# A change to a kernel

A Trainium2 kernel in raw Bass. Each change is traced through the code before it is run; then its result is given, and at the end why.

## The inputs

From the reference program:

~~~python
kernel_name = 'mk_conv_preact_d2_conv_nchw32_r2_99e93e'
_drawn_inputs = setup_inputs
def setup_inputs(seed: int=0):
    np.random.seed(seed)
    _w = jnp.asarray
    def _rec_inputs():
        import jax
        import jax.numpy as jnp
        _gk = jax.random.key(seed)
        x = -0.000125 + 0.9999 * jax.random.normal(jax.random.fold_in(_gk, 1), (16, 32, 128, 128), jnp.float32)
        return x
    x = _rec_inputs()
    def _L0_conv_setup():
        import jax, jax.numpy as jnp
        import numpy as np
        STRIDE = 1
        PADDING = 1
        key = jax.random.key(seed)
        k1, k2 = jax.random.split(key)
        x = jax.random.normal(k1, (16, 32, 128, 128), dtype=jnp.float32)
        weight = jax.random.normal(k2, (32, 32, 3, 3), dtype=jnp.float32) * 0.05
        threshold = jnp.array([0.04], dtype=jnp.float32)
        return {'x': x, 'weight': weight, 'threshold': threshold}
    _L0_conv_all = _L0_conv_setup()
    _L0_conv_in = {k: v for k, v in _L0_conv_all.items() if k in ('weight', 'threshold')}
    del _L0_conv_all
    def _L1_conv_setup():
        import jax, jax.numpy as jnp
        import numpy as np
        BS, CIN, COUT, H, W, K = (16, 32, 32, 112, 112, 5)
        key = jax.random.key(seed)
        k1, k2 = jax.random.split(key)
        img = jax.random.normal(k1, (BS, CIN, H, W), dtype=jnp.float32)
        kernel = jax.random.uniform(k2, (COUT, CIN, K, K), dtype=jnp.float32, minval=-0.1, maxval=0.1)
        bias = jnp.zeros((COUT,), dtype=jnp.float32)
        return {'img': img, 'kernel': kernel, 'bias': bias}
    _L1_conv_all = _L1_conv_setup()
    _L1_conv_in = {k: v for k, v in _L1_conv_all.items() if k in ('kernel', 'bias')}
    del _L1_conv_all
    return {'x': x, 'L0_conv_weight': _L0_conv_in['weight'], 'L0_conv_threshold': _L0_conv_in['threshold'], 'L1_conv_kernel': _L1_conv_in['kernel'], 'L1_conv_bias': _L1_conv_in['bias']}
def setup_inputs(seed=0):
    import zlib
    import numpy as np
    out = dict(_drawn_inputs(seed))
    spreads = {'L1_conv_bias': (0.0, 0.1)}
    factors = {}
    for name, (base, spread) in spreads.items():
        noise = np.random.default_rng([zlib.crc32(name.encode()), seed]).standard_normal(out[name].shape)
        drawn = base * np.exp(spread * noise) if base else spread * noise
        out[name] = jnp.asarray(drawn.astype(out[name].dtype))
    for name, factor in factors.items():
        out[name] = (out[name] * factor).astype(out[name].dtype)
    return out
~~~

## The kernel

This version passes the check below. Lines that stand in the diff are not repeated here, as marked.

~~~python
from contextlib import ExitStack
import concourse.bass as bass
import concourse.mybir as mybir
F32 = mybir.dt.float32
F16 = mybir.dt.float16
U32 = mybir.dt.uint32
ALU = mybir.AluOpType
ACT = mybir.ActivationFunctionType
AX = mybir.AxisListType
C = 32
Q = 4
P = Q * C
K3, K5 = 3, 5
GROUP = 2
EPS = 1e-5
SLOTS = 8
BANKS = 4
B_MEAN, B_VAR, B_SETUP = 4, 5, 6
PIX = 2.0 ** 7
LOW = 2.0 ** 11
WTOP = 2.0 ** 14
class Image:
    def __init__(self, k, c):
        self.k, self.c = k, c
    def __add__(self, d):
        return Image(self.k, self.c + d)
    def number(self):
        return self.c if isinstance(self.k, int) and self.k == 0 else 2 * self.k + self.c
    def buffer(self):
# ... lines 30 to 41 stand in the diff
        def sem(name):
            return ctx.enter_context(nc.semaphore(name))
        x_odd = sbuf("x_odd", [P, NJ + 1, W])
        x_even = sbuf("x_even", [P, 2, NJ, W])
        mid = sbuf("mid", [P, 2, NJ, W])
        conv_out = sbuf("conv_out", [P, BANKS, JS, W])
        a_hi = sbuf("a_hi", [P, NJ + 1, PITCH], F16)
        a_lo = sbuf("a_lo", [P, NJ + 1, PITCH], F16)
        b_hi = sbuf("b_hi", [P, NJ, PITCH], F16)
# ... lines 51 to 56 stand in the diff
        bn = sbuf("bn", [P, 2, SLOTS, 6])
        mv = sbuf("mv", [P, 2, 2])
        gmean = sbuf("gmean", [P, 2])
        spread = sbuf("spread", [P, 2])
        gvar = sbuf("gvar", [P, 2])
        root = sbuf("root", [P, 2])
        rinv = sbuf("rinv", [P, 2])
        newton = sbuf("newton", [P, 2])
        gscale = sbuf("gscale", [P, 2])
        zrow = sbuf("zrow", [C, W])
        carrier = sbuf("carrier", [P, 2])
        w3 = sbuf("w3", [P, C, T3])
        w5 = sbuf("w5", [P, C, T5])
        w3n = sbuf("w3n", [P, C, T3])
        parts3 = [sbuf(f"w3_{n}", [P, C, T3], F16) for n in ("hi", "his", "lo")]
        parts5 = [sbuf(f"w5_{n}", [P, C, T5], F16) for n in ("hi", "his", "lo")]
        thr = sbuf("thr", [P, 1])
        bias = sbuf("bias", [P, 1])
        ones = sbuf("ones", [P, P])
        score = sbuf("score", [P, T3])
        mask = sbuf("mask", [P, T3])
        mask0 = sbuf("mask0", [P, T3])
        small = sbuf("small", [P, 8])
        bound = sbuf("bound", [P, 2])
        power = sbuf("power", [P, 2])
        wfac = sbuf("wfac", [P, 2])
# ... lines 83 to 89 stand in the diff
        wchain = sem("wchain")
        ones_set = sem("ones_set")
        zeroed = sem("zeroed")
        w_summed = sem("w_summed")
        w3_split = sem("w3_split")
        w5_split = sem("w5_split")
        s3_set = sem("s3_set")
        placed = sem("placed")
        odd_in = sem("odd_in")
        even_in = [sem("even_in0"), sem("even_in1")]
        stored = [sem("stored0"), sem("stored1")]
        c1_done = sem("c1_done")
        c1_read = sem("c1_read")
        c2_done = sem("c2_done")
        c2_read = sem("c2_read")
        out_added = sem("out_added")
        bn_x = sem("bn_x")
        bn_mid = sem("bn_mid")
        stat_ready = sem("stat_ready")
        mean_mixed = sem("mean_mixed")
        spread_ready = sem("spread_ready")
        var_mixed = sem("var_mixed")
        var_ready = sem("var_ready")
        root_ready = sem("root_ready")
        gstep = sem("gstep")
# ... lines 115 to 133 stand in the diff
            turn(Image(0, -1), first=True)
# ... lines 135 to 143 stand in the diff
            return image.rearrange("c (j q) w -> q c j w", q=Q)[r]
# ... lines 145 to 157 stand in the diff
                                      rows(x[im.number()], q)).then_inc(even_in[im.buffer()], 16)
            def load_odd(im):
                for q in range(Q):
# ... lines 161 to 174 stand in the diff
                        load_even(i + 2)
                if inner or last or end:
                    o = i + -1
                    for s in range(0, SLOTS, 2):
                        sp.wait_ge(out_added, SLOTS * o.number() + s + 2)
                        for q in range(Q):
                            nc.sync.dma_start(
# ... lines 182 to 198 stand in the diff
        def _(pool):
            nc.gpsimd.memset(zrow[:, :], 0.0)
# ... lines 201 to 214 stand in the diff
            copies = [0]
            def place(dst, src):
                nc.gpsimd.tensor_copy(dst, src).then_inc(placed, 1)
                copies[0] += 1
# ... lines 219 to 240 stand in the diff
                    m = mid[:, o.buffer(), s * JS:(s + 1) * JS, :]
                    nc.gpsimd.tensor_tensor(m, m, conv_out[:, s % BANKS, :, :], ALU.add).then_inc(out_added, 1)
            with pool.Fori(0, N // 2) as k:
                turn(Image(k, 0))
                turn(Image(k, 1))
        @block.scalar
        def _(act):
            def high(which, j, i):
                if which == 1:
                    n = i + 1
                    act.wait_ge(norm1, ITEMS1 * n.number() + j + 1)
                    if j < 4:
                        src = x_odd[:, j * RUN1:(j + 1) * RUN1, :]
                        dst = a_hi[:, j * RUN1:(j + 1) * RUN1, 2:2 + W]
                    else:
# ... lines 256 to 270 stand in the diff
                        nc.scalar.activation(conv_out[:, s % BANKS, :, :],
                                             psum[:, s % BANKS, :].rearrange("p (j w) -> p j w", j=JS),
                                             ACT.Identity, bias=bias[:, 0:1], scale=unscale[:, 1:2]).then_inc(c2_read, 1)
                    if end:
                        continue
                    if s == 2:
                        act.wait_ge(var_ready, i.number() + 2)
                        c0, c1 = (0, 1) if first else (1, 2) if last else (0, 2)
# ... lines 279 to 340 stand in the diff
                        v = x_odd[:, j * RUN1:(j + 1) * RUN1, :]
                        m, s = gmean[:, 0:1], gscale[:, 0:1]
                    else:
                        v = x_odd[0:C, NJ, :]
                        m, s = gmean[0:C, 0:1], gscale[0:C, 0:1]
# ... lines 346 to 352 stand in the diff
                if which == 1:
                    n = i + 1
                    count = ITEMS1 * n.number() + j + 1
                    dve.wait_ge(hi1, count)
                    if j < 4:
                        part, b0, b1 = slice(0, P), j * RUN1, (j + 1) * RUN1
                    else:
                        part, b0, b1 = slice(0, C), NJ, NJ + 1
# ... lines 361 to 373 stand in the diff
                    nc.vector.scalar_tensor_tensor(m_lo[:, j % 2, :, :], m_hi[:, 1 + j * JS:1 + (j + 1) * JS, 2:2 + W],
                                                   -LOW, norm[:, j % 2, :, :], ALU.mult, ALU.add).then_inc(lo2, 1)
                    dve.wait_ge(lo2, count)
                    for t in range(2):
                        dst = pairs[:, j * JS + t:(j + 1) * JS + t, 1 - t, 2:2 + W]
                        src = slice(2 * C * t, 2 * C * (t + 1))
                        nc.vector.tensor_copy(dst[0:2 * C], m_hi[src, 1 + j * JS:1 + (j + 1) * JS, 2:2 + W])
                        last = nc.vector.tensor_copy(dst[2 * C:P], m_lo[src, j % 2, :, :])
                    last.then_inc(ready2, 1)
# ... lines 383 to 388 stand in the diff
                if not first:
                    if not (isinstance(i.k, int) and i.number() < 2):
                        dve.wait_ge(stored[i.buffer()], 16 * Q * (SLOTS // 2) * i.uses())
                    for s in range(SLOTS):
                        dve.wait_ge(c1_done, SLOTS * i.number() + s + 1)
                        nc.vector.scalar_tensor_tensor(
                            mid[:, i.buffer(), s * JS:(s + 1) * JS, :],
                            psum[:, s % BANKS, :].rearrange("p (j w) -> p j w", j=JS), unscale[:, 0:1],
                            x_even[:, i.buffer(), s * JS:(s + 1) * JS, :], ALU.mult, ALU.add).then_inc(c1_read, 1)
                        if s:
                            stats_mid(s - 1)
# ... lines 400 to 408 stand in the diff
                if not first:
                    dve.wait_ge(bn_mid, SLOTS * (i.number() + 1))
                    nc.vector.memset(carrier[:, 1:2], 0.0)
                    nc.vector.bn_aggr(mv[:, 1, :], bn[:, 1, :, :].rearrange("p s k -> p (s k)")).then_inc(stat_ready, 1)
                dve.wait_ge(stat_ready, 1 if first else 2 * N if last else 2 * i.number() + 3)
                c0, c1 = (0, 1) if first else (1, 2) if last else (0, 2)
                stage = i.number() + 1
                done = [0]
                def step(ins):
                    done[0] += 1
                    ins.then_inc(gstep, 1)
                    dve.wait_ge(gstep, STEPS_G * stage + done[0])
                dve.wait_ge(mean_mixed, stage + 1)
                step(nc.vector.tensor_copy(gmean[:, c0:c1], psum[:, B_MEAN, c0:c1]))
                step(nc.vector.tensor_tensor(spread[:, c0:c1], mv[:, c0:c1, 0], gmean[:, c0:c1], ALU.subtract))
                step(nc.vector.tensor_tensor(spread[:, c0:c1], spread[:, c0:c1], spread[:, c0:c1], ALU.mult))
                nc.vector.tensor_tensor(spread[:, c0:c1], spread[:, c0:c1], mv[:, c0:c1, 1], ALU.add).then_inc(spread_ready, 1)
                dve.wait_ge(var_mixed, stage + 1)
                nc.vector.tensor_scalar(gvar[:, c0:c1], psum[:, B_VAR, c0:c1], EPS, None, ALU.add).then_inc(var_ready, 1)
                dve.wait_ge(root_ready, stage + 1)
                step(nc.vector.reciprocal(rinv[:, c0:c1], root[:, c0:c1]))
                step(nc.vector.tensor_tensor(newton[:, c0:c1], gvar[:, c0:c1], rinv[:, c0:c1], ALU.mult))
                step(nc.vector.tensor_tensor(newton[:, c0:c1], newton[:, c0:c1], rinv[:, c0:c1], ALU.mult))
# ... lines 432 to 448 stand in the diff
            def over_partitions(col, src, n):
                nc.tensor.matmul(psum[:, B_SETUP, col:col + n], ones[:, :], src, start=True, stop=True).then_inc(w_summed, 1)
# ... lines 451 to 462 stand in the diff
                        src = ((a_hi, b_hi), (a_lo, b_lo), (a_hi, b_hi))[p][t]
                        last = nc.tensor.matmul(
                            psum[t * 2 * C:(t + 1) * 2 * C, s % BANKS, :].rearrange("p (j w) -> p j w", j=JS),
                            s3[:, p, dx, :], src[:, s * JS:(s + 1) * JS, 1 + dx:1 + dx + W],
                            start=(m == 0), stop=(m == len(products) - 1))
# ... lines 468 to 483 stand in the diff
                last.then_inc(c2_done, 1)
            def mix_mean(i, c0, c1):
                pe.wait_ge(stat_ready, 2 * N if c0 else 1 if c1 == 1 else 2 * i + 3)
                nc.tensor.matmul(psum[:, B_MEAN, c0:c1], mix[:, :], mv[:, c0:c1, 0], start=True, stop=True).then_inc(mean_mixed, 1)
            def mix_var(i, c0, c1):
                pe.wait_ge(spread_ready, i + 2)
                nc.tensor.matmul(psum[:, B_VAR, c0:c1], mix[:, :], spread[:, c0:c1], start=True, stop=True).then_inc(var_mixed, 1)
            def turn(i, first=False, inner=False, last=False, end=False):
                c0, c1 = (0, 1) if first else (1, 2) if last else (0, 2)
                if not (first or end):
                    for s in range(SLOTS):
                        if s >= BANKS:
                            pe.wait_ge(c1_read, SLOTS * i + s + 1 - BANKS)
                        elif inner and not isinstance(i, int) or last or (isinstance(i, int) and i >= 2):
                            pe.wait_ge(c2_read, SLOTS * (i - 2) + s + 1 + BANKS)
                        conv3(i, s)
                if inner or last or end:
                    for s in range(SLOTS):
                        if s >= BANKS:
                            pe.wait_ge(c2_read, SLOTS * (i - 1) + s + 1 - BANKS)
                        elif end:
                            pe.wait_ge(c2_read, SLOTS * (i - 2) + s + 1 + BANKS)
                        else:
                            pe.wait_ge(c1_read, SLOTS * i + s + 1 + BANKS)
                        conv5(i - 1, s)
                        if s == 0 and not end:
                            mix_mean(i, c0, c1)
                        if s == 1 and not end:
                            mix_var(i, c0, c1)
                else:
                    mix_mean(i, c0, c1)
                    mix_var(i, c0, c1)
# ... lines 516 to 522 stand in the diff
            turn(N - 1, last=True)
            turn(N, end=True)
_INS = ["x", "L0_conv_weight", "L0_conv_threshold", "L1_conv_kernel", "L1_conv_bias"]
def kernel(**inputs):
    import numpy as np
    import concourse.bacc as bacc
    from concourse.bass_utils import run_bass_kernel_spmd as run
    nc = bacc.Bacc("TRN2", target_bir_lowering=False, num_devices=1)
    arrays, args = {}, []
    for name in _INS:
        a = np.ascontiguousarray(inputs[name])
        arrays[name + "_dram"] = a
        args.append(nc.dram_tensor(name + "_dram", a.shape, mybir.dt.from_np(a.dtype), kind="ExternalInput").ap())
    group = (np.arange(P) % C) // GROUP
    mix = (group[:, None] == group[None, :]).astype(np.float32) / (Q * GROUP)
    arrays["mix_dram"] = mix
    args.append(nc.dram_tensor("mix_dram", mix.shape, F32, kind="ExternalInput").ap())
    shape = arrays["x_dram"].shape
    args.append(nc.dram_tensor("out_dram", shape, F32, kind="ExternalOutput").ap())
    two_blocks(nc, *args)
    return run(nc, [arrays], core_ids=[0]).results[0]["out_dram"]
~~~

## The check

Each version is built for the chip and then run in the instruction-level simulator with its race detector on. The run must end, and the outputs must be finite and agree with the reference within bounds. A version can fail by a data race, a semaphore race, a deadlock, NaN or inf, wrong values, a read of memory that it has not written, or a refusal by the build. The simulator fills memory that was never written with NaN and refuses most reads of bytes that still belong to an earlier tile.

## Change 1, to the kernel above

~~~diff
--- before.py
+++ after.py
@@ -30,12 +30,30 @@
         return self.c % 2
     def uses(self):
         return self.k + self.c // 2
+def stationary5():
+    found = []
+    for o in range(2):
+        for d in range(-1, 2):
+            for r in range(2):
+                dy = 2 * d + r - o + K5 // 2
+                if 0 <= dy < K5:
+                    found += [("pair", half + r, d + 1, o, dy, half // 2) for half in (0, 2)]
+                    if d:
+                        found += [("side", 2 * side + r, t, o, dy, side) for t in range(2) if d == 2 * t - 1
+                                  for side in range(2)]
+        for t in range(2):
+            for q in range(Q):
+                dy = q - 2 * t - o + K5 // 2
+                if 0 <= dy < K5:
+                    found.append(("low", q, t, o, dy, 0))
+    return found
 def two_blocks(nc, x, w3_dram, thr_dram, w5_dram, bias_dram, mix_dram, out):
     N, _, H, W = x.shape
     NJ = H // Q
     JS = NJ // SLOTS
     PITCH = W + 4
     T3, T5 = K3 * K3, K5 * K5
+    DX2 = (K5 + 1) // 2
     with ExitStack() as ctx:
         def sbuf(name, shape, dt=F32):
             return ctx.enter_context(nc.sbuf_tensor(name, shape, dt))
@@ -51,6 +69,7 @@
         b_lo = sbuf("b_lo", [P, NJ, PITCH], F16)
         m_hi = sbuf("m_hi", [P, NJ + 2, PITCH], F16)
         pairs = sbuf("pairs", [P, NJ + 1, 2, PITCH], F16)
+        beside = sbuf("beside", [P, NJ + 1, 2, PITCH], F16)
         norm = sbuf("norm", [P, 2, JS, W])
         m_lo = sbuf("m_lo", [P, 2, JS, W], F16)
         mix = sbuf("mix", [P, P])
@@ -83,7 +102,8 @@
         unscale = sbuf("unscale", [P, 2])
         s3 = sbuf("s3", [P, 3, K3, 2 * C], F16)
         s5_pair = sbuf("s5_pair", [P, 3, K5, 2 * C], F16)
-        s5_low = sbuf("s5_low", [P, 2, 2, K5, 2 * C], F16)
+        s5_low = sbuf("s5_low", [P, 2, K5, 2 * C], F16)
+        s5_side = sbuf("s5_side", [P, 2, DX2, 2 * C], F16)
         psum = ctx.enter_context(nc.psum_tensor("psum", [P, 8, 512], F32))
         w_loaded = sem("w_loaded")
         wstep = sem("wstep")
@@ -115,19 +135,23 @@
         pad_set = sem("pad_set")
         norm1 = sem("norm1")
         hi1 = sem("hi1")
+        b_set = sem("b_set")
         lo1 = sem("lo1")
         ready1 = sem("ready1")
         norm2 = sem("norm2")
         hi2 = sem("hi2")
         lo2 = sem("lo2")
         ready2 = sem("ready2")
+        beside2 = sem("beside2")
         RUN1 = NJ // 4
         ITEMS1 = 5
         ITEMS2 = SLOTS
         PLAN = {2: [(1, 0), (2, 0), (2, 1)], 3: [(1, 1), (2, 2)], 4: [(1, 2), (2, 3)],
                 5: [(1, 3), (2, 4)], 6: [(1, 4), (2, 5)], 7: [(2, 6), (2, 7)]}
-        def plan(i_first, i_last):
-            return {s: [t for t in ts if not (t[0] == 2 and i_first) and not (t[0] == 1 and i_last)]
+        def plan(i, first, last):
+            if not first and isinstance(i.k, int) and i.number() == 0:
+                return {2: [(1, j) for j in range(ITEMS1)] + [(2, j) for j in range(ITEMS2)]}
+            return {s: [t for t in ts if not (t[0] == 2 and first) and not (t[0] == 1 and last)]
                     for s, ts in PLAN.items()}
         STEPS_G = 8
         def turns(eng, turn):
@@ -135,9 +159,11 @@
             turn(Image(0, 0))
             turn(Image(0, 1), inner=True)
             turn(Image(0, 2), inner=True)
-            with eng.Fori(0, (N - 4) // 2) as k:
+            with eng.Fori(0, (N - 6) // 2) as k:
                 turn(Image(k, 3), inner=True)
                 turn(Image(k, 4), inner=True)
+            turn(Image(0, N - 3), inner=True)
+            turn(Image(0, N - 2), inner=True)
             turn(Image(0, N - 1), last=True)
             turn(Image(0, N), end=True)
         def rows(image, r):
@@ -145,13 +171,6 @@
         block = ctx.enter_context(nc.Block())
         @block.sync
         def _(sp):
-            for q in range(Q):
-                part = slice(q * C, (q + 1) * C)
-                sp.dma_start(w3[part, :, :], w3_dram.rearrange("o i a b -> i o (a b)")).then_inc(w_loaded, 16)
-                sp.dma_start(w5[part, :, :], w5_dram.rearrange("o i a b -> i o (a b)")).then_inc(w_loaded, 16)
-                sp.dma_start(bias[part, :], bias_dram.rearrange("(o a) -> o a", a=1)).then_inc(w_loaded, 16)
-            sp.dma_start(thr[:, :], thr_dram.rearrange("(a o) -> a o", a=1).to_broadcast([P, 1])).then_inc(w_loaded, 16)
-            sp.dma_start(mix[:, :], mix_dram).then_inc(w_loaded, 16)
             def load_even(im):
                 for q in range(Q):
                     nc.sync.dma_start(x_even[q * C:(q + 1) * C, im.buffer(), :, :],
@@ -161,14 +180,22 @@
                     first = 1 if q == 0 else 0
                     nc.sync.dma_start(x_odd[q * C:(q + 1) * C, first:first + NJ, :],
                                       rows(x[im.number()], (q + 3) % Q)).then_inc(odd_in, 16)
+            load_even(Image(0, 0))
+            for q in range(Q):
+                part = slice(q * C, (q + 1) * C)
+                sp.dma_start(w3[part, :, :], w3_dram.rearrange("o i a b -> i o (a b)")).then_inc(w_loaded, 16)
+                sp.dma_start(w5[part, :, :], w5_dram.rearrange("o i a b -> i o (a b)")).then_inc(w_loaded, 16)
+                sp.dma_start(bias[part, :], bias_dram.rearrange("(o a) -> o a", a=1)).then_inc(w_loaded, 16)
+            sp.dma_start(thr[:, :], thr_dram.rearrange("(a o) -> a o", a=1).to_broadcast([P, 1])).then_inc(w_loaded, 16)
+            sp.dma_start(mix[:, :], mix_dram).then_inc(w_loaded, 16)
             def turn(i, first=False, inner=False, last=False, end=False):
                 if first:
-                    load_even(i + 1)
                     load_odd(i + 1)
                     load_even(i + 2)
                     return
                 if not (last or end):
                     sp.wait_ge(lo1, ITEMS1 * (i.number() + 1))
+                    sp.wait_ge(b_set, ITEMS1 * (i.number() + 1))
                     load_odd(i + 1)
                     sp.wait_ge(c1_read, SLOTS * (i.number() + 1))
                     if not isinstance(i.k, int) or i.number() < N - 2:
@@ -182,17 +209,7 @@
                                 rows(out[o.number()], q)[:, s * JS:(s + 2) * JS, :],
                                 mid[q * C:(q + 1) * C, o.buffer(), s * JS:(s + 2) * JS, :],
                             ).then_inc(stored[o.buffer()], 16)
-            turn(Image(0, -1), first=True)
-            turn(Image(0, 0))
-            turn(Image(0, 1), inner=True)
-            turn(Image(0, 2), inner=True)
-            with sp.Fori(0, (N - 6) // 2) as k:
-                turn(Image(k, 3), inner=True)
-                turn(Image(k, 4), inner=True)
-            turn(Image(0, N - 3), inner=True)
-            turn(Image(0, N - 2), inner=True)
-            turn(Image(0, N - 1), last=True)
-            turn(Image(0, N), end=True)
+            turns(sp, turn)
             for b in range(2):
                 sp.wait_ge(stored[b], 16 * Q * (SLOTS // 2) * (N // 2))
         @block.gpsimd
@@ -201,14 +218,16 @@
             for t in (a_hi, a_lo, b_hi, b_lo, m_hi):
                 nc.gpsimd.memset(t[:, :, 0:2], 0.0)
                 nc.gpsimd.memset(t[:, :, PITCH - 2:PITCH], 0.0)
-            nc.gpsimd.memset(pairs[:, :, :, 0:2], 0.0)
-            nc.gpsimd.memset(pairs[:, :, :, PITCH - 2:PITCH], 0.0)
+            for t in (pairs, beside):
+                nc.gpsimd.memset(t[:, :, :, 0:2], 0.0)
+                nc.gpsimd.memset(t[:, :, :, PITCH - 3:PITCH], 0.0)
+                nc.gpsimd.memset(t[:, 0, 0, 2:PITCH - 3], 0.0)
+                nc.gpsimd.memset(t[:, NJ, 1, 2:PITCH - 3], 0.0)
             nc.gpsimd.memset(m_hi[:, 0, 2:2 + W], 0.0)
             nc.gpsimd.memset(m_hi[:, NJ + 1, 2:2 + W], 0.0)
-            nc.gpsimd.memset(pairs[:, 0, 0, 2:2 + W], 0.0)
-            nc.gpsimd.memset(pairs[:, NJ, 1, 2:2 + W], 0.0)
             nc.gpsimd.memset(s5_pair[:, :, :, :], 0.0)
-            nc.gpsimd.memset(s5_low[:, :, :, :, :], 0.0).then_inc(zeroed, 1)
+            nc.gpsimd.memset(s5_side[:, :, :, :], 0.0)
+            nc.gpsimd.memset(s5_low[:, :, :, :], 0.0).then_inc(zeroed, 1)
             pool.wait_ge(w5_split, 3)
             pool.wait_ge(zeroed, 1)
             hi, his, lo = parts5
@@ -219,22 +238,15 @@
                 pool.wait_ge(placed, copies[0])
             def taps(t, part, dy):
                 return t[part, :, dy * K5:(dy + 1) * K5].rearrange("p o t -> p t o")
-            for d in range(-1, 2):
-                for r in range(2):
-                    for o in range(2):
-                        dy = 2 * d + r - o + K5 // 2
-                        if 0 <= dy < K5:
-                            for half, t in ((0, hi), (2, his)):
-                                part = slice((half + r) * C, (half + r + 1) * C)
-                                place(s5_pair[part, d + 1, :, o * C:(o + 1) * C], taps(t, part, dy))
-            for t in range(2):
-                for off in range(2):
-                    for q in range(Q):
-                        for o in range(2):
-                            dy = Q * (off + t - 1) + q - 2 * t - o + K5 // 2
-                            if 0 <= dy < K5:
-                                part = slice(q * C, (q + 1) * C)
-                                place(s5_low[part, t, off, :, o * C:(o + 1) * C], taps(lo, part, dy))
+            for kind, q, at, o, dy, side in stationary5():
+                part, col = slice(q * C, (q + 1) * C), slice(o * C, (o + 1) * C)
+                if kind == "pair":
+                    place(s5_pair[part, at, :, col], taps((hi, his)[side], part, dy))
+                elif kind == "low":
+                    place(s5_low[part, at, :, col], taps(lo, part, dy))
+                else:
+                    src = lo[part, :, dy * K5 + side:(dy + 1) * K5:2].rearrange("p o t -> p t o")
+                    place(s5_side[part, at, 0:DX2 - side, col], src)
             def turn(o):
                 for s in range(SLOTS):
                     pool.wait_ge(c2_read, SLOTS * o.number() + s + 1)
@@ -256,15 +268,31 @@
                         src = x_odd[0:C, NJ, :]
                         dst = a_hi[0:C, NJ, 2:2 + W]
                     nc.scalar.activation(dst, src, ACT.Copy, scale=1.0 / LOW).then_inc(hi1, 1)
+                    b0, b1 = (j * RUN1, (j + 1) * RUN1) if j < 4 else (NJ, NJ + 1)
+                    if j < 4:
+                        nc.scalar.activation(b_hi[0:2 * C, b0:b1, 2:2 + W], x_odd[2 * C:P, b0:b1, :],
+                                             ACT.Copy, scale=1.0 / LOW)
+                    b0 = max(b0, 1)
+                    half = 2 * C if j < 4 else C
+                    nc.scalar.activation(b_hi[2 * C:2 * C + half, b0 - 1:b1 - 1, 2:2 + W], x_odd[0:half, b0:b1, :],
+                                         ACT.Copy, scale=1.0 / LOW).then_inc(b_set, 1)
                 else:
                     act.wait_ge(norm2, ITEMS2 * i.number() + j + 1)
                     nc.scalar.activation(m_hi[:, 1 + j * JS:1 + (j + 1) * JS, 2:2 + W], norm[:, j % 2, :, :],
                                          ACT.Copy, scale=1.0 / LOW).then_inc(hi2, 1)
+                    for t in range(2):
+                        src = norm[2 * C * t:2 * C * (t + 1), j % 2, :, :]
+                        at = slice(j * JS + t, (j + 1) * JS + t)
+                        nc.scalar.activation(beside[0:2 * C, at, 1 - t, 2:2 + W], src, ACT.Copy, scale=1.0 / LOW)
+                        last = nc.scalar.activation(beside[2 * C:P, at, 1 - t, 1:1 + W], src, ACT.Copy, scale=1.0 / LOW)
+                    last.then_inc(beside2, 1)
             def turn(i, first=False, inner=False, last=False, end=False):
                 o = i + -1
-                steps = plan(first, last)
+                steps = plan(i, first, last)
                 for s in range(SLOTS):
                     if inner or last or end:
+                        if s == 0 and isinstance(o.k, int) and o.number() == 0:
+                            act.wait_ge(wstep, 1)
                         act.wait_ge(c2_done, SLOTS * o.number() + s + 1)
                         if s >= BANKS or not (isinstance(o.k, int) and o.number() == 0):
                             act.wait_ge(out_added, SLOTS * o.number() + s + 1 - BANKS)
@@ -279,62 +307,69 @@
                         nc.scalar.activation(root[:, c0:c1], gvar[:, c0:c1], ACT.Sqrt).then_inc(root_ready, 1)
                     for which, j in steps.get(s, []):
                         high(which, j, i)
-            act.wait_ge(wstep, 1)
             turns(act, turn)
         @block.vector
         def _(dve):
             nc.vector.memset(ones[:, :], 1.0).then_inc(ones_set, 1)
             nc.vector.memset(s3[:, :, :, :], 0.0)
-            for t in (a_hi, a_lo):
-                nc.vector.memset(t[C:2 * C, NJ, 2:2 + W], 0.0)
+            for t in (b_hi, b_lo):
+                nc.vector.memset(t[P - C:P, NJ - 1, 2:2 + W], 0.0)
             steps_w = [0]
             def own_step(ins):
                 steps_w[0] += 1
                 ins.then_inc(wchain, 1)
                 dve.wait_ge(wchain, steps_w[0])
-            dve.wait_ge(w_loaded, 16 * 14)
-            own_step(nc.vector.tensor_reduce(score[:, :], w3[:, :, :].rearrange("p o t -> p t o"), AX.X, ALU.add,
-                                             apply_absolute_value=True))
-            own_step(nc.vector.tensor_scalar(small[:, 0:1], thr[:, :], 0.0, None, ALU.max))
-            own_step(nc.vector.tensor_scalar(mask[:, :], score[:, :], 1.0 / C, small[:, 0:1], ALU.mult, ALU.subtract))
-            own_step(nc.vector.tensor_scalar(mask[:, :], mask[:, :], 0.0, None, ALU.is_gt))
-            own_step(nc.vector.tensor_scalar(mask0[:, :], score[:, :], 1.0 / C, 0.0, ALU.mult, ALU.is_gt))
-            own_step(nc.vector.tensor_reduce(small[:, 1:2], mask[:, :], AX.X, ALU.add))
-            dve.wait_ge(w_summed, 1)
-            own_step(nc.vector.tensor_scalar(small[:, 2:3], psum[:, B_SETUP, 0:1], 1.0 / (Q * C * T3), 0.01,
-                                             ALU.mult, ALU.is_le))
-            own_step(nc.vector.scalar_tensor_tensor(mask[:, :], mask0[:, :], small[:, 2:3], mask[:, :], ALU.mult, ALU.max))
-            for t in range(T3):
-                own_step(nc.vector.tensor_scalar(w3n[:, :, t], w3[:, :, t], mask[:, t:t + 1], None, ALU.mult))
-            own_step(nc.vector.tensor_reduce(bound[:, 0:1], w3n[:, :, :].rearrange("p o t -> p (o t)"), AX.X, ALU.max,
-                                             apply_absolute_value=True))
-            own_step(nc.vector.tensor_reduce(bound[:, 1:2], w5[:, :, :].rearrange("p o t -> p (o t)"), AX.X, ALU.max,
-                                             apply_absolute_value=True))
-            dve.wait_ge(w_summed, 2)
-            own_step(nc.vector.tensor_scalar(power[:, :], psum[:, B_SETUP, 8:10], 2.0 ** -100, None, ALU.max))
-            own_step(nc.vector.tensor_scalar(power[:, :].bitcast(U32), power[:, :].bitcast(U32), 0x7F800000, None,
-                                             ALU.bitwise_and))
-            own_step(nc.vector.reciprocal(wfac[:, :], power[:, :]))
-            own_step(nc.vector.tensor_scalar(wfac[:, :], wfac[:, :], WTOP, None, ALU.mult))
-            own_step(nc.vector.tensor_scalar(unscale[:, :], power[:, :], 1.0 / (WTOP * PIX), None, ALU.mult))
-            for w, n, (hi, his, lo), split in ((w3n, 0, parts3, w3_split), (w5, 1, parts5, w5_split)):
+            def input_stats(n):
+                dve.wait_ge(even_in[n.buffer()], 16 * Q * (n.uses() + 1))
+                for s in range(SLOTS):
+                    nc.vector.bn_stats(bn[:, 0, s, :], x_even[:, n.buffer(), s * JS:(s + 1) * JS, :]).then_inc(bn_x, 1)
+            def split_weights(w, n, parts, split):
+                hi, his, lo = parts
                 own_step(nc.vector.tensor_scalar(w[:, :, :], w[:, :, :], wfac[:, n:n + 1], None, ALU.mult))
                 own_step(nc.vector.tensor_copy(hi[:, :, :], w[:, :, :]))
                 nc.vector.tensor_scalar(his[:, :, :], hi[:, :, :], 1.0 / LOW, None, ALU.mult).then_inc(split, 1)
                 nc.vector.tensor_tensor(lo[:, :, :], w[:, :, :], hi[:, :, :], ALU.subtract).then_inc(split, 2)
-            dve.wait_ge(w3_split, 3)
-            for n, t in enumerate(parts3):
-                for q in range(Q):
-                    for o in range(2):
-                        if 0 <= q - o < K3:
-                            part = slice(q * C, (q + 1) * C)
-                            last = nc.vector.tensor_copy(
-                                s3[part, n, :, o * C:(o + 1) * C],
-                                t[part, :, (q - o) * K3:(q - o + 1) * K3].rearrange("p o t -> p t o"))
-            last.then_inc(s3_set, 1)
-            dve.wait_ge(s3_set, 1)
-            nc.vector.memset(small[:, 3:4], 0.0).then_inc(wstep, 1)
-            dve.wait_ge(zeroed, 1)
+            def setup3():
+                dve.wait_ge(w_loaded, 16 * 14)
+                own_step(nc.vector.tensor_reduce(score[:, :], w3[:, :, :].rearrange("p o t -> p t o"), AX.X, ALU.add,
+                                                 apply_absolute_value=True))
+                own_step(nc.vector.tensor_scalar(small[:, 0:1], thr[:, :], 0.0, None, ALU.max))
+                own_step(nc.vector.tensor_scalar(mask[:, :], score[:, :], 1.0 / C, small[:, 0:1], ALU.mult, ALU.subtract))
+                own_step(nc.vector.tensor_scalar(mask[:, :], mask[:, :], 0.0, None, ALU.is_gt))
+                own_step(nc.vector.tensor_scalar(mask0[:, :], score[:, :], 1.0 / C, 0.0, ALU.mult, ALU.is_gt))
+                own_step(nc.vector.tensor_reduce(small[:, 1:2], mask[:, :], AX.X, ALU.add))
+                dve.wait_ge(w_summed, 1)
+                own_step(nc.vector.tensor_scalar(small[:, 2:3], psum[:, B_SETUP, 0:1], 1.0 / (Q * C * T3), 0.01,
+                                                 ALU.mult, ALU.is_le))
+                own_step(nc.vector.scalar_tensor_tensor(mask[:, :], mask0[:, :], small[:, 2:3], mask[:, :], ALU.mult, ALU.max))
+                for t in range(T3):
+                    ins = nc.vector.tensor_scalar(w3n[:, :, t], w3[:, :, t], mask[:, t:t + 1], None, ALU.mult)
+                own_step(ins)
+                own_step(nc.vector.tensor_reduce(bound[:, 0:1], w3n[:, :, :].rearrange("p o t -> p (o t)"), AX.X, ALU.max,
+                                                 apply_absolute_value=True))
+                own_step(nc.vector.tensor_reduce(bound[:, 1:2], w5[:, :, :].rearrange("p o t -> p (o t)"), AX.X, ALU.max,
+                                                 apply_absolute_value=True))
+                dve.wait_ge(w_summed, 2)
+                own_step(nc.vector.tensor_scalar(power[:, :], psum[:, B_SETUP, 8:10], 2.0 ** -100, None, ALU.max))
+                own_step(nc.vector.tensor_scalar(power[:, :].bitcast(U32), power[:, :].bitcast(U32), 0x7F800000, None,
+                                                 ALU.bitwise_and))
+                own_step(nc.vector.reciprocal(wfac[:, :], power[:, :]))
+                own_step(nc.vector.tensor_scalar(wfac[:, :], wfac[:, :], WTOP, None, ALU.mult))
+                own_step(nc.vector.tensor_scalar(unscale[:, :], power[:, :], 1.0 / (WTOP * PIX), None, ALU.mult))
+                split_weights(w3n, 0, parts3, w3_split)
+                dve.wait_ge(w3_split, 3)
+                for n, t in enumerate(parts3):
+                    for q in range(Q):
+                        for o in range(2):
+                            if 0 <= q - o < K3:
+                                part = slice(q * C, (q + 1) * C)
+                                last = nc.vector.tensor_copy(
+                                    s3[part, n, :, o * C:(o + 1) * C],
+                                    t[part, :, (q - o) * K3:(q - o + 1) * K3].rearrange("p o t -> p t o"))
+                last.then_inc(s3_set, 1)
+            def setup5():
+                split_weights(w5, 1, parts5, w5_split)
+                nc.vector.memset(small[:, 3:4], 0.0).then_inc(wstep, 1)
             def normalize(which, j, i):
                 if which == 1:
                     if j < 4:
@@ -346,7 +381,7 @@
                     nc.vector.tensor_scalar(v, v, m, s, ALU.subtract, ALU.mult).then_inc(norm1, 1)
                 else:
                     if j >= 2:
-                        dve.wait_ge(hi2, ITEMS2 * i.number() + j - 1)
+                        dve.wait_ge(beside2, ITEMS2 * i.number() + j - 1)
                     nc.vector.tensor_scalar(norm[:, j % 2, :, :], mid[:, i.buffer(), j * JS:(j + 1) * JS, :],
                                             gmean[:, 1:2], gscale[:, 1:2], ALU.subtract, ALU.mult).then_inc(norm2, 1)
             def low(which, j, i):
@@ -361,13 +396,12 @@
                     nc.vector.scalar_tensor_tensor(a_lo[part, b0:b1, 2:2 + W], a_hi[part, b0:b1, 2:2 + W], -LOW,
                                                    x_odd[part, b0:b1, :], ALU.mult, ALU.add).then_inc(lo1, 1)
                     dve.wait_ge(lo1, count)
-                    for a, b in ((a_hi, b_hi), (a_lo, b_lo)):
-                        if j < 4:
-                            nc.vector.tensor_copy(b[0:2 * C, b0:b1, 2:2 + W], a[2 * C:P, b0:b1, 2:2 + W])
-                        first = max(b0, 1)
-                        last = nc.vector.tensor_copy(b[2 * C:P, first - 1:b1 - 1, 2:2 + W],
-                                                     a[0:2 * C, first:b1, 2:2 + W])
-                    last.then_inc(ready1, 1)
+                    if j < 4:
+                        nc.vector.tensor_copy(b_lo[0:2 * C, b0:b1, 2:2 + W], a_lo[2 * C:P, b0:b1, 2:2 + W])
+                    first = max(b0, 1)
+                    half = 2 * C if j < 4 else C
+                    nc.vector.tensor_copy(b_lo[2 * C:2 * C + half, first - 1:b1 - 1, 2:2 + W],
+                                          a_lo[0:half, first:b1, 2:2 + W]).then_inc(ready1, 1)
                 else:
                     count = ITEMS2 * i.number() + j + 1
                     dve.wait_ge(hi2, count)
@@ -383,6 +417,10 @@
             def turn(i, first=False, inner=False, last=False, end=False):
                 if end:
                     return
+                if first:
+                    setup3()
+                elif isinstance(i.k, int) and i.number() == 0:
+                    setup5()
                 def stats_mid(s):
                     dve.wait_ge(c1_read, SLOTS * i.number() + s + 1)
                     nc.vector.bn_stats(bn[:, 1, s, :], mid[:, i.buffer(), s * JS:(s + 1) * JS, :]).then_inc(bn_mid, 1)
@@ -400,9 +438,6 @@
                     stats_mid(SLOTS - 1)
                 if not last:
                     n = i + 1
-                    dve.wait_ge(even_in[n.buffer()], 16 * Q * (n.uses() + 1))
-                    for s in range(SLOTS):
-                        nc.vector.bn_stats(bn[:, 0, s, :], x_even[:, n.buffer(), s * JS:(s + 1) * JS, :]).then_inc(bn_x, 1)
                     dve.wait_ge(bn_x, SLOTS * (n.number() + 1))
                     nc.vector.memset(carrier[:, 0:1], 0.0)
                     nc.vector.bn_aggr(mv[:, 0, :], bn[:, 0, :, :].rearrange("p s k -> p (s k)")).then_inc(stat_ready, 1)
@@ -432,17 +467,23 @@
                 step(nc.vector.tensor_scalar(newton[:, c0:c1], newton[:, c0:c1], -0.5, 1.5, ALU.mult, ALU.add))
                 step(nc.vector.scalar_tensor_tensor(gscale[:, c0:c1], rinv[:, c0:c1], PIX * LOW, newton[:, c0:c1],
                                                     ALU.mult, ALU.mult))
+                if first:
+                    dve.wait_ge(zeroed, 1)
                 if not last:
                     dve.wait_ge(odd_in, 16 * Q * (stage + 1))
                     nc.vector.tensor_scalar(x_odd[0:C, 0, :], zrow[:, :], gmean[0:C, 0:1], None, ALU.add).then_inc(pad_set, 1)
                     dve.wait_ge(pad_set, stage + 1)
-                steps = plan(first, last)
+                steps = plan(i, first, last)
                 flat = [(s, *t) for s in range(SLOTS) for t in steps.get(s, [])]
+                ahead = not (isinstance(i.k, int) and i.number() > N - 3)
                 for n in range(len(flat) + 1):
                     if n < len(flat):
                         normalize(*flat[n][1:], i)
                     if n:
                         low(*flat[n - 1][1:], i)
+                    if ahead and n == max(len(flat) - 4, 0):
+                        input_stats(i + 2)
+            input_stats(Image(0, 0))
             turns(dve, turn)
         @block.tensor
         def _(pe):
@@ -451,12 +492,13 @@
             pe.wait_ge(ones_set, 1)
             pe.wait_ge(wchain, 6)
             over_partitions(0, small[:, 1:2], 1)
-            pe.wait_ge(wchain, 8 + T3 + 2)
+            pe.wait_ge(wchain, 11)
             over_partitions(8, bound[:, 0:2], 2)
             pe.wait_ge(w_loaded, 16 * 14)
             def conv3(i, s):
                 n = i
                 pe.wait_ge(ready1, ITEMS1 * n + s // 2 + 1 + s % 2)
+                pe.wait_ge(b_set, ITEMS1 * n + s // 2 + 1 + s % 2)
                 products = [(p, dx) for p in range(3) for dx in range(K3)]
                 for m, (p, dx) in enumerate(products):
                     for t in range(2):
@@ -468,16 +510,19 @@
                 last.then_inc(c1_done, 1)
             def conv5(i, s):
                 pe.wait_ge(ready2, ITEMS2 * i + min(s + 2, SLOTS))
+                pe.wait_ge(beside2, ITEMS2 * i + min(s + 2, SLOTS))
                 products = [("pair", d, dx) for d in range(3) for dx in range(K5)]
-                products += [("low", off, dx) for off in range(2) for dx in range(K5)]
+                products += [("low", 0, dx) for dx in range(K5)] + [("side", 0, dx) for dx in range(0, K5, 2)]
                 for m, (kind, d, dx) in enumerate(products):
                     for t in range(2):
                         if kind == "pair":
                             b, h = divmod(t + d, 2)
                             wt, src = s5_pair[:, d, dx, :], pairs[:, s * JS + b:(s + 1) * JS + b, h, dx:dx + W]
+                        elif kind == "low":
+                            wt, src = s5_low[:, t, dx, :], m_hi[:, s * JS + 1:(s + 1) * JS + 1, dx:dx + W]
                         else:
-                            b = t + d
-                            wt, src = s5_low[:, t, d, dx, :], m_hi[:, s * JS + b:(s + 1) * JS + b, dx:dx + W]
+                            wt = s5_side[:, t, dx // 2, :]
+                            src = beside[:, s * JS + t:(s + 1) * JS + t, t, dx:dx + W]
                         last = nc.tensor.matmul(
                             psum[t * 2 * C:(t + 1) * 2 * C, s % BANKS, :].rearrange("p (j w) -> p j w", j=JS),
                             wt, src, start=(m == 0), stop=(m == len(products) - 1))
@@ -516,7 +561,7 @@
             turn(-1, first=True)
             pe.wait_ge(s3_set, 1)
             turn(0)
-            pe.wait_ge(placed, 2 * 10 + 2 * 2 * K5)
+            pe.wait_ge(placed, len(stationary5()))
             turn(1, inner=True)
             with pe.Fori(2, N - 1) as i:
                 turn(i, inner=True)
~~~

### Trace

1. The hunks, in order.
- `stationary5()` is new, and so is `DX2 = 3`.
- New SBUF buffer `beside`; `s5_low` loses a dimension; `s5_side` is new.
- New semaphores `b_set` and `beside2`.
- `plan` takes `i` and puts all of turn 0's items at s=2. `turns` peels N-3 and N-2.
- SP: `load_even(0)` comes before the weights, a `b_set` wait is added, and `turns` is used.
- Pool: memsets for `pairs` and `beside`; placement is driven by the list.
- ACT: writes `b_hi` and `beside`; the `wstep` wait moves to turn 1.
- DVE: pad memset now on `b_hi`/`b_lo`; setup is split into `setup3`/`setup5`; one wait serves nine `w3n` products; `norm` reuse waits on `beside2`; `low` copies only `b_lo`; input statistics run one image ahead; the `zeroed` wait moves.
- PE: wchain 11, new waits, new conv5 products, a new `placed` total.

2. Space. N=16, NJ=32, JS=4, W=128, PITCH=132. Bytes per partition:
- x_odd 16896, x_even 32768, mid 32768, conv_out 8192: 90624.
- a pair 17424, b pair 16896, m_hi 8976, pairs 17424, beside 17424: 168768.
- norm 4096, m_lo 2048, mix 512, weights and fp16 parts 12032, stationaries 5120, and about 1.7 KB of small tensors: about 194.3 KB.
The Trainium skill's SBUF page gives about 208 KiB (212992 bytes) usable on trn2. It fits.

3. Does ACT give `b_hi` the right rows? `x_odd` quadrant q holds row 4j+q-1. `b_hi[0:2C, b0:b1]` takes quadrants 2 and 3, rows 4j+1 and 4j+2. The upper half takes `x_odd[0:half, b0:b1]` at `b0 - 1`. Item 0 fills rows 0..6, item 1 fills 7..14, item 3 fills 23..30, and item 4 fills row 31 of quadrant 2 only. Quadrant 3 of row 31 is the padding row, zeroed by `memset(t[P - C:P, NJ - 1, 2:2 + W], 0.0)`. Row NJ of `a_hi`/`a_lo` quadrant 1, no longer zeroed, is not read: conv3 stops at row 31, and the `b_lo` copy for j=4 uses `half = C`. Each read byte has a writer.

4. Can PE read `b_hi` early, or ACT overwrite it early? conv3 waits `b_set` ≥ 5n + s//2+1+s%2: s=0 needs 1 (rows 0..3), s=1 needs 2 (row 7 included), s=7 needs 5. The unsignalled first activation precedes the signalled one on ACT, which the skill calls strict FIFO. For overwriting, image i+1's `norm1` is raised only after DVE's turn i passes `wait_ge(c1_done, SLOTS * i.number() + s + 1)` for s=7. ACT waits on `norm1`, so conv3(i) has ended. Reloading `x_odd` waits on both `lo1` and `b_set` ≥ 5(i+1). Closed.

5. Could `norm` be overwritten while ACT still reads it for `beside`? Within an image, j≥2 waits `beside2` ≥ 8i+j-1, so item j-2 is finished. Items 0 and 1 of the next image have no direct wait. However, DVE's turn first passes `wait_ge(root_ready, stage + 1)`, and that ACT square root follows all of ACT's `high` calls from the preceding turn, items 6 and 7 included. FIFO order on ACT closes it.

6. `beside` contents. Item j, t=0 writes index 4j..4j+3 of half 1; t=1 writes 4j+1..4j+4 of half 0. Index 0 of half 0 and index 32 of half 1 are memset in columns 2:129, with 0:2 and 129:132 also memset, so all 132 columns are covered. The lower partitions hold columns 2:130, the upper ones 1:129. The upper reading at dx=4 takes 4:132, where 129..131 are zero. Overwritten memset bytes are ordered: DVE waits `zeroed` in the first turn, before any `norm1` or `norm2`, and ACT follows those. `zrow` and the pads of `a_*`, `b_*` are covered by the same wait, and PE meets it through `ready1`.

7. Is PE's use of `beside` ordered? conv5 s reads index up to 4s+4, whose half 1 comes from item s+1; the wait is min(s+2,8). For overwriting, ACT at s=k, having waited c2_done for slot k, writes item k-1 (and item 0 at k=2, item 7 at k=7), before k=7 at most index 4k. The next conv5 begins at 4k+4. At s=7 all reads are done. Turn 0 bunches everything at s=2, but there is no earlier conv5.

8. Weight algebra. For t=0, `m_hi[s*JS+1...]` holds pairs 0 and 1, and the missing pair -1 is `beside` index j, half 0, rows 4j-2 and 4j-1. For t=1, the missing pair +1 is index j+1, half 1. `d == 2 * t - 1` selects exactly those. dy for low is q-2t-o+2, and for side 2d+r-o+2. Side 0 holds taps 0, 2, 4; side 1 holds taps 1, 3 against data shifted by one column; its third slot remains the memset zero. The stepped slice has 3 or 2 elements, matching `0:DX2 - side`, if it counts as Python slicing does; the rounding is not printed.

9. Counts. Pair entries: 10×2=20. Side: 6×2=12. Low: 3+4+4+3=14. Total 46, equal to the number of `place` calls and to PE's `len(stationary5())`. wchain: six steps to `small[:,1:2]`, then 7 and 8, `w3n` 9, bounds 10 and 11; PE waits 11. The eight unsignalled `w3n` products precede the signalled one on DVE's strict FIFO.

10. Input statistics. Image 0 is done before `turns`, image 1 in turn -1, image i+2 in turn i up to 13. Turn i waits bn_x ≥ 8(i+2), exactly what has been issued. `ahead` is true for 13 (image 15) and false for 14 and 15. The loop runs k=0..4, images 3..12. `n == max(len(flat)-4, 0)` is hit once: 1 for five items, 9 for thirteen. `bn[:,0]` is rewritten only after DVE has waited `stat_ready` for the aggregate that reads it.

11. Deadlock? In turn i DVE waits for image i+2's load. SP's turn i needs lo1 and b_set for image i (raised in turn i-1), c1_read 8(i+1) (raised earlier in this DVE turn), and the stores of image i-2 issued, which need PE and ACT turn i-1 and Pool's turn for image i-2; DVE has supplied all their norms. No cycle. At the start, Pool raises `zeroed` before waiting `w5_split`. `setup5` is at DVE's turn 0, and ACT needs `wstep` only in turn 1, so turn -1's ACT work is free. PE waits `placed` only after turn(0).

12. Moved `wstep`: ACT's first use of `unscale` and `bias` is conv5 of image 0, in turn 1 at s=0, where `act.wait_ge(wstep, 1)` stands. `wstep` follows the `unscale` write and the `w_loaded` wait on DVE. PE takes `s3` by `s3_set`. Operands of the new activations start at partitions 0 or 64 in SBUF, which ACT reads and writes.

13. No fault was found. The riskiest new access is ACT's longer reading of `norm` across images, closed by `dve.wait_ge(root_ready, stage + 1)`. The residual doubt is the stepped slice's rounding. The forecast is a pass.

Verdict before the run: it passes the check (chance of passing: 87 in 100).

### Result

The version passed the check.

## Why change 1 passed

A near version deadlocked:

~~~text
DeadlockException: Deadlock detected!
simulate(): machine quiescent with 20 timeline(s) still parked — deadlock:
  core 0 I-1279: parked on SemWait { wait: SyncWait { sync_type: semaphore, id: 135, ant_name: Some("norm2"), wait_mode: sem_ge_reg, wait_value: None, wait_reg: Some("Activation_tmp_1276") }, receive_overhead_ns: 8 }
  core 0 I-2500: parked on SemWait { wait: SyncWait { sync_type: semaphore, id: 111, ant_name: Some("even_in0"), wait_mode: sem_ge_reg, wait_value: None, wait_reg: Some("DVE_tmp_2497") }, receive_overhead_ns: 7 }
[cut]
~~~

From that version to this one:

~~~diff
--- before.py
+++ after.py
@@ -160,7 +160,9 @@
             turn(Image(0, 1), inner=True)
             turn(Image(0, 2), inner=True)
-            with eng.Fori(0, (N - 4) // 2) as k:
+            with eng.Fori(0, (N - 6) // 2) as k:
                 turn(Image(k, 3), inner=True)
                 turn(Image(k, 4), inner=True)
+            turn(Image(0, N - 3), inner=True)
+            turn(Image(0, N - 2), inner=True)
             turn(Image(0, N - 1), last=True)
             turn(Image(0, N), end=True)
@@ -208,15 +210,5 @@
                                 mid[q * C:(q + 1) * C, o.buffer(), s * JS:(s + 2) * JS, :],
                             ).then_inc(stored[o.buffer()], 16)
-            turn(Image(0, -1), first=True)
-            turn(Image(0, 0))
-            turn(Image(0, 1), inner=True)
-            turn(Image(0, 2), inner=True)
-            with sp.Fori(0, (N - 6) // 2) as k:
-                turn(Image(k, 3), inner=True)
-                turn(Image(k, 4), inner=True)
-            turn(Image(0, N - 3), inner=True)
-            turn(Image(0, N - 2), inner=True)
-            turn(Image(0, N - 1), last=True)
-            turn(Image(0, N), end=True)
+            turns(sp, turn)
             for b in range(2):
                 sp.wait_ge(stored[b], 16 * Q * (SLOTS // 2) * (N // 2))
~~~

The easiest place to break is the statistics lookahead. `input_stats(i + 2)` waits on `even_in` for an image two turns on, and only `ahead = not (isinstance(i.k, int) and i.number() > N - 3)` stops it. By the code, that guard can be false only where `i.k` is a Python integer.

With N = 16, `eng.Fori(0, (N - 6) // 2)` runs k = 0..4, images 3..12. The peeled `turn(Image(0, N - 3), inner=True)` still looks ahead to image 15; the peeled `turn(Image(0, N - 2), inner=True)` gives 14 > 13 and does not.

The near version looped to (N - 4) // 2 = 6. At k = 5 the turn of `Image(k, 4)`, image 14, kept `ahead` true and asked for image 16: `even_in0` ≥ 16·4·(8 + 1) = 576. SP had its own peeled list and loads only images 0..15, so that semaphore stops at 8·64 = 512. The message shows this `even_in0` wait with a register value, as in a loop. The `norm2` wait is likely ACT at item 5: DVE stopped at n = 9, after normalizing items 0..4 of that image. Now all users of `turns`, SP included, share the one peeled list.

The trace in hindsight. The forecast was right. Step 10 decided it: loop images 3..12, `ahead` true for 13 and false for 14 and 15, `bn_x` ≥ 8(i+2). It did not say that the result depends on the guard's `isinstance` test and the peel, and step 13 ranked the cross-image `norm` reads as the riskiest access instead. Recounted: 46 placements, `wchain` 11, and 192576 bytes before the small tensors all hold. Step 8 left open how a stepped slice rounds; the build and the matching values settle it for this kernel. Steps 4, 5 and 9 rest on the strict FIFO of ACT and DVE; the pass agrees in the simulator and settles nothing about the chip.

To carry over. When a change adds a lookahead to a turn that also runs inside a runtime loop, put the last loop index into it: a guard that tests for a Python integer does nothing there, so if that guard is kept, every turn that must skip the lookahead has to be peeled.
